# Feed-forward gate/up phase: a different choice of which product slots GpSimd computes and which VectorE computes

A Trainium2 kernel in raw Bass, reviewed for correctness before it was run.

## The reference

~~~python
import numpy as np
import jax
import jax.numpy as jnp
def _softmax(x, axis=-1):
    return jax.nn.softmax(x, axis=axis)
def _gelu(x):
    return jax.nn.gelu(x, approximate=True)
def _silu(x):
    return jax.nn.silu(x)
def _sigmoid(x):
    return jax.nn.sigmoid(x)
def _layernorm(x, axis=-1, eps=1e-05):
    m = jnp.mean(x, axis=axis, keepdims=True)
    v = jnp.var(x, axis=axis, keepdims=True)
    return (x - m) / jnp.sqrt(v + eps)
def _scatter_add(tgt, idx, src, axis=0):
    return tgt.at[idx].add(src)
def _segment_sum(src, seg, n):
    return jax.ops.segment_sum(src, seg, n)
kernel_name = 'mk_flamingo_gated_d1_seqx_r4_95a286'
def setup_inputs(seed: int=0):
    np.random.seed(seed)
    _w = jnp.asarray
    def _rec_inputs():
        import jax
        import jax.numpy as jnp
        _rk = jax.random.key(seed)
        x = 7.22e-05 + 1 * jax.random.normal(jax.random.fold_in(_rk, 1), (8, 512, 256), jnp.float32)
        _lenS = 512 - jax.random.randint(jax.random.fold_in(_rk, 7), (8,), 0, max(1, 512 // 4) + 1, jnp.int32)
        _lenS2 = 512 - jax.random.randint(jax.random.fold_in(_rk, 8), (8,), 0, max(1, 512 // 4) + 1, jnp.int32)
        _ctx_1024P = jax.random.normal(jax.random.fold_in(_rk, 11), (8, 16, 256), jnp.float32)
        _ctx_1024c = jax.random.dirichlet(jax.random.fold_in(_rk, 511), 0.3 * jnp.ones((16,), jnp.float32), (8, 512))
        _ctx_1024t = jnp.einsum('bsk,bkd->bsd', _ctx_1024c, _ctx_1024P)
        _ctx_1024t = _ctx_1024t * jax.lax.rsqrt(jnp.mean(jnp.square(_ctx_1024t)) + 1e-12) * 0.953939
        ctx_1024 = 4.13588e-05 + 0.999923 * (_ctx_1024t + 0.3 * jax.random.normal(jax.random.fold_in(_rk, 611), (8, 512, 256), jnp.float32))
        _g = jax.random.normal(jax.random.fold_in(_rk, 9001), (2, 1), jnp.float32)
        _g = jnp.sign(_g) * jnp.maximum(jnp.abs(_g), 1.0) + (_g == 0) * 1.0
        g_xattn = _g[0]
        g_ffn = _g[1]
        return (x, ctx_1024, g_xattn, g_ffn)
    x, ctx_1024, g_xattn, g_ffn = _rec_inputs()
    def _L0_xattn_setup():
        import jax, jax.numpy as jnp
        import numpy as np
        D_MODEL = 256
        NUM_HEADS = 16
        HEAD_DIM = D_MODEL // NUM_HEADS
        MAX_SEQ = 128
        def rope_tables(seq_len, dim):
            inv_freq = 1.0 / 10000.0 ** (jnp.arange(0, dim, 2, dtype=jnp.float32) / dim)
            t = jnp.arange(seq_len, dtype=jnp.float32)
            freqs = jnp.einsum('i,j->ij', t, inv_freq)
            emb = jnp.concatenate([freqs, freqs], axis=-1)
            return (jnp.cos(emb), jnp.sin(emb))
        def rotate_half(x):
            x1, x2 = jnp.split(x, 2, axis=-1)
            return jnp.concatenate([-x2, x1], axis=-1)
        key = jax.random.key(seed)
        ks = jax.random.split(key, 12)
        B, S, D = (16, 128, D_MODEL)
        s = 1.0 / np.sqrt(D)
        inp = {'query': jax.random.normal(ks[0], (B, S, D), jnp.float32), 'key': jax.random.normal(ks[1], (B, S, D), jnp.float32), 'value': jax.random.normal(ks[2], (B, S, D), jnp.float32), 'Wq': jax.random.normal(ks[3], (D, D), jnp.float32) * s, 'bq': jnp.zeros((D,), jnp.float32), 'Wk': jax.random.normal(ks[4], (D, D), jnp.float32) * s, 'bk': jnp.zeros((D,), jnp.float32), 'Wv': jax.random.normal(ks[5], (D, D), jnp.float32) * s, 'bv': jnp.zeros((D,), jnp.float32), 'Wo': jax.random.normal(ks[6], (D, D), jnp.float32) * s, 'bo': jnp.zeros((D,), jnp.float32)}
        return inp
    _L0_xattn_all = _L0_xattn_setup()
    _L0_xattn_in = {k: v for k, v in _L0_xattn_all.items() if k in ('Wq', 'bq', 'Wk', 'bk', 'Wv', 'bv', 'Wo', 'bo')}
    del _L0_xattn_all
    def _L0_ffn_setup():
        import jax, jax.numpy as jnp
        import numpy as np
        QMAX = 127.0
        def _ste_round(v):
            return v + jax.lax.stop_gradient(jnp.round(v) - v)
        def _act_fake_quant(x, clip_factor):
            scale = jax.nn.sigmoid(clip_factor) * jnp.max(jnp.abs(x)) / QMAX
            return jnp.clip(_ste_round(x / scale), -QMAX - 1.0, QMAX) * scale
        def _weight_fake_quant(w):
            scale = jnp.max(jnp.abs(w), axis=1, keepdims=True) / QMAX
            return jnp.clip(_ste_round(w / scale), -QMAX - 1.0, QMAX) * scale
        key = jax.random.key(seed)
        k1, k2, k3, k4 = jax.random.split(key, 4)
        B, S, H, I = (8, 2048, 256, 704)
        return {'x': jax.random.normal(k1, (B, S, H), dtype=jnp.float32), 'clip_x': jnp.full((1,), 4.0, dtype=jnp.float32), 'clip_down': jnp.full((1,), 4.0, dtype=jnp.float32), 'w_gate': jax.random.normal(k2, (I, H), dtype=jnp.float32) * 0.02, 'w_up': jax.random.normal(k3, (I, H), dtype=jnp.float32) * 0.02, 'w_down': jax.random.normal(k4, (H, I), dtype=jnp.float32) * 0.02}
    _L0_ffn_all = _L0_ffn_setup()
    _L0_ffn_in = {k: v for k, v in _L0_ffn_all.items() if k in ('clip_x', 'clip_down', 'w_gate', 'w_up', 'w_down')}
    del _L0_ffn_all
    return {'x': x, 'ctx_1024': ctx_1024, 'g_xattn': g_xattn, 'g_ffn': g_ffn, 'L0_xattn_Wq': _L0_xattn_in['Wq'], 'L0_xattn_bq': _L0_xattn_in['bq'], 'L0_xattn_Wk': _L0_xattn_in['Wk'], 'L0_xattn_bk': _L0_xattn_in['bk'], 'L0_xattn_Wv': _L0_xattn_in['Wv'], 'L0_xattn_bv': _L0_xattn_in['bv'], 'L0_xattn_Wo': _L0_xattn_in['Wo'], 'L0_xattn_bo': _L0_xattn_in['bo'], 'L0_ffn_clip_x': _L0_ffn_in['clip_x'], 'L0_ffn_clip_down': _L0_ffn_in['clip_down'], 'L0_ffn_w_gate': _L0_ffn_in['w_gate'], 'L0_ffn_w_up': _L0_ffn_in['w_up'], 'L0_ffn_w_down': _L0_ffn_in['w_down']}
def reference(x, ctx_1024, g_xattn, g_ffn, L0_xattn_Wq, L0_xattn_bq, L0_xattn_Wk, L0_xattn_bk, L0_xattn_Wv, L0_xattn_bv, L0_xattn_Wo, L0_xattn_bo, L0_ffn_clip_x, L0_ffn_clip_down, L0_ffn_w_gate, L0_ffn_w_up, L0_ffn_w_down):
    import jax
    import jax.numpy as jnp
    def _L0_xattn_ref(query, key, value, Wq, bq, Wk, bk, Wv, bv, Wo, bo):
        import jax, jax.numpy as jnp
        import numpy as np
        D_MODEL = 256
        NUM_HEADS = 16
        HEAD_DIM = D_MODEL // NUM_HEADS
        MAX_SEQ = 128
        def rope_tables(seq_len, dim):
            inv_freq = 1.0 / 10000.0 ** (jnp.arange(0, dim, 2, dtype=jnp.float32) / dim)
            t = jnp.arange(seq_len, dtype=jnp.float32)
            freqs = jnp.einsum('i,j->ij', t, inv_freq)
            emb = jnp.concatenate([freqs, freqs], axis=-1)
            return (jnp.cos(emb), jnp.sin(emb))
        def rotate_half(x):
            x1, x2 = jnp.split(x, 2, axis=-1)
            return jnp.concatenate([-x2, x1], axis=-1)
        B, S, D = query.shape
        H, Hd = (NUM_HEADS, HEAD_DIM)
        scale = Hd ** (-0.5)
        def proj(x, W, b):
            y = jnp.einsum('bsd,ed->bse', x, W) + b
            return y.reshape(B, S, H, Hd).transpose(0, 2, 1, 3)
        q = proj(query, Wq, bq)
        k = proj(key, Wk, bk)
        v = proj(value, Wv, bv)
        cos, sin = rope_tables(S, Hd)
        cos = cos[None, None]
        sin = sin[None, None]
        q = q * cos + rotate_half(q) * sin
        k = k * cos + rotate_half(k) * sin
        attn = jnp.einsum('bhqd,bhkd->bhqk', q, k) * scale
        attn_w = jax.nn.softmax(attn, axis=-1)
        out = jnp.einsum('bhqk,bhkd->bhqd', attn_w, v)
        out = out.transpose(0, 2, 1, 3).reshape(B, S, D)
        out = jnp.einsum('bsd,ed->bse', out, Wo) + bo
        return out
    def _L0_ffn_ref(x, clip_x, clip_down, w_gate, w_up, w_down):
        import jax, jax.numpy as jnp
        import numpy as np
        QMAX = 127.0
        def _ste_round(v):
            return v + jax.lax.stop_gradient(jnp.round(v) - v)
        def _act_fake_quant(x, clip_factor):
            scale = jax.nn.sigmoid(clip_factor) * jnp.max(jnp.abs(x)) / QMAX
            return jnp.clip(_ste_round(x / scale), -QMAX - 1.0, QMAX) * scale
        def _weight_fake_quant(w):
            scale = jnp.max(jnp.abs(w), axis=1, keepdims=True) / QMAX
            return jnp.clip(_ste_round(w / scale), -QMAX - 1.0, QMAX) * scale
        xq = _act_fake_quant(x, clip_x[0])
        gate = jnp.einsum('bsh,ih->bsi', xq, _weight_fake_quant(w_gate))
        up = jnp.einsum('bsh,ih->bsi', xq, _weight_fake_quant(w_up))
        h = _act_fake_quant(jax.nn.silu(gate) * up, clip_down[0])
        return jnp.einsum('bsi,hi->bsh', h, _weight_fake_quant(w_down))
    x = x + jnp.tanh(g_xattn[0]) * _L0_xattn_ref(_layernorm(x, axis=-1), ctx_1024, ctx_1024, L0_xattn_Wq, L0_xattn_bq, L0_xattn_Wk, L0_xattn_bk, L0_xattn_Wv, L0_xattn_bv, L0_xattn_Wo, L0_xattn_bo)
    x = x + jnp.tanh(g_ffn[0]) * _L0_ffn_ref(_layernorm(x, axis=-1), L0_ffn_clip_x, L0_ffn_clip_down, L0_ffn_w_gate, L0_ffn_w_up, L0_ffn_w_down)
    return x
_drawn_inputs = setup_inputs
def setup_inputs(seed=0):
    import zlib
    import numpy as np
    out = dict(_drawn_inputs(seed))
    spreads = {'L0_xattn_bq': (0.0, 0.673),
     'L0_xattn_bk': (0.0, 0.8),
     'L0_xattn_bv': (0.0, 0.1),
     'L0_xattn_bo': (0.0, 0.1)}
    factors = {}
    for name, (base, spread) in spreads.items():
        noise = np.random.default_rng([zlib.crc32(name.encode()), seed]).standard_normal(out[name].shape)
        drawn = base * np.exp(spread * noise) if base else spread * noise
        out[name] = jnp.asarray(drawn.astype(out[name].dtype))
    for name, factor in factors.items():
        out[name] = (out[name] * factor).astype(out[name].dtype)
    return out
~~~

## The kernel before

This version passed the check below.

Parts that the change does not touch are left out, as marked.

~~~python
from contextlib import ExitStack
import numpy as np
import concourse.bass as bass
from concourse import mybir
F32 = mybir.dt.float32
BF16 = mybir.dt.bfloat16
ALU = mybir.AluOpType
ACT = mybir.ActivationFunctionType
AX = mybir.AxisListType
B, S, D = 8, 512, 256
H, HD = 16, 16
INNER = 704
P = 128
NT = B * S // P
TPB = S // P
KC = D // P
HPU = 4
UPB = H // HPU
NU = B * UPB
TERMS_Q = (0, 0, 0, 1, 1, 2)
TERMS_K = (0, 1, 2, 0, 1, 0)
NTERM = len(TERMS_Q)
ROWS = NTERM * HD
MROWS = 2
EPS = 1e-5
QMAX = 127.0
MAGIC = 12582912.0
SCALE = HD ** -0.5
NI = INNER // P
REST = INNER - NI * P
NIC = NI + 1
NROW = 2 * NIC + KC * NIC * P // D
PAIRS = NT // 8
SLOTS = 2 * NI + 1
DMA = 16
# ... lines 36 to 50 left out
def build(nc, a, scratch, out_dram):
    top = ExitStack()
    with top:
        def sb(stack, name, shape, dt=F32):
            return stack.enter_context(nc.sbuf_tensor(name, shape, dt))
        def ps(stack, name, shape, dt=F32):
            return stack.enter_context(nc.psum_tensor(name, shape, dt))
        def sem(name):
            return top.enter_context(nc.semaphore(name))
        X = sb(top, "X", [P, NT, D])
        V = sb(top, "V", [P, NT, D])
# ... lines 62 to 79 left out
        WD = NROW - KC
# ... lines 81 to 85 left out
        LN_CONST = (0.5, 0.25, 1.0 / D, EPS, -0.5)
# ... lines 87 to 92 left out
        LN_STEPS = 9
# ... lines 94 to 127 left out
        NLOAD = 2 * NTERM * DMA
# ... lines 129 to 186 left out
        NSTORE = 3 * DMA
# ... lines 188 to 198 left out
        CONSTS = 6
# ... lines 200 to 509 left out
        NWT = 5
# ... lines 511 to 514 left out
        with nc.Block() as block:
# ... lines 516 to 713 left out
                take_max(0, -1)
                over_batches(act, body, B, True)
                take_out(B, 0)
                for hf in range(2):
                    take_attn(B, hf)
            @block.vector
            def _(dve):
                def maxima(b, g, h, qts):
                    for qt in qts:
                        n = 16 * (UPB * b + g) + 4 * h + qt
                        dve.wait_ge(mx_ready, n + 1)
                        nc.vector.tensor_reduce(negm[g % 2][:, h * TPB + qt:h * TPB + qt + 1], mx_ps[bank(TPB * h + qt)][:], op=ALU.max,
                                                axis=AX.X, negate=True).then_inc(mx_read, 1)
                def normalise(b, g):
                    n = UPB * b + g - 1
                    dve.wait_ge(outT_ready, n)
                    src = misc_ps[:].rearrange("p (t h e) -> p t h e", t=TPB, h=HPU)
                    nc.vector.reciprocal(recip[:], src[:, :, :, HD]).then_inc(recip_ready, 1)
                    dve.wait_ge(recip_ready, n)
                    og = (g - 2) % UPB
                    dst = attn[:, :, og * HPU * HD:(og + 1) * HPU * HD].rearrange("p t (h d) -> p t h d", d=HD)
                    nc.vector.tensor_tensor(dst, src[:, :, :, 0:HD], recip[:].unsqueeze(3).broadcast_to([P, TPB, HPU, HD]), ALU.mult)\
                        .then_inc(attn_ready, 1)
                def residual(b, hf):
                    dve.wait_ge(wo_ready, 2 * (b - 1) + hf + 1)
                    dve.wait_ge(xb_ready, b)
                    xt = X[:, bass.ds(TPB * (b - 1) + 2 * hf, 2), :]
                    src = tail_ps[hf] if is_tail(b) else misc_ps[:]
                    nc.vector.tensor_tensor(xt, src.rearrange("p (t d) -> p t d", t=2), xt, ALU.add).then_inc(x1_ready, 1)
                def x1_statistics(b, hf):
                    dve.wait_ge(x1_ready, 2 * (b - 1) + hf + 1)
                    for t in range(2):
                        T = TPB * (b - 1) + 2 * hf + t
                        nc.vector.bn_stats(stats[:, bass.ds(T, 1), :].rearrange("p o s -> p (o s)"),
                                           X[:, bass.ds(T, 1), :].rearrange("p o d -> p (o d)")).then_inc(stats_ready[1], 1)
                def x1_normalise(b):
                    dve.wait_ge(ln_ready[1], b + 1)
                    for t in range(TPB):
                        T = TPB * b + t
                        nc.vector.tensor_scalar(V[:, bass.ds(T, 1), :].rearrange("p o d -> p (o d)"), X[:, bass.ds(T, 1), :].rearrange("p o d -> p (o d)"),
                                                mean[:, bass.ds(T, 1)], rstd[:, bass.ds(T, 1)], ALU.subtract, ALU.mult).then_inc(xn_done, 1)
                def x1_largest(b):
                    dve.wait_ge(xn_done, TPB * (b + 1))
                    nc.vector.tensor_reduce(xmax[:, bass.ds(b, 1)], V[:, bass.ds(TPB * b, TPB), :], op=ALU.max, axis=AX.XY, apply_absolute_value=True)
                def body(b):
                    for g in range(UPB):
                        mb, mg = (b, g + 2) if g < 2 else (b + 1, g - 2)
                        ahead = not (is_last(b) and g >= 2)
                        for kt in range(TPB):
                            if ahead:
                                maxima(mb, mg, kt, (0, 1))
                            if kt == 0 and not (is_first(b) and g < 2):
                                normalise(b, g)
                            if kt == 2 and g >= 2 and not is_first(b):
                                residual(b, g - 2)
                            if ahead:
                                maxima(mb, mg, kt, (2, 3))
                            if kt == 3 and g >= 2 and not is_first(b):
                                x1_statistics(b, g - 2)
                            if g == 1 and kt == 2 and beyond_second(b):
                                x1_largest(b - 2)
                            if is_last(b) and g >= 2 and 4 * (g - 2) + kt < NWT:
                                keep_weights(4 * (g - 2) + kt)
                            if is_last(b) and g == 3 and kt == 1:
                                dve.wait_ge(ds_ready, 1)
                                nc.vector.tensor_scalar(dscale[:], mx_ps[1][:, 0:D], tanhg[:, 1:2], None, ALU.mult).then_inc(ds_read, 1)
                pieces = [(wgT[:].rearrange("p c (i q) -> p (c i) q", q=P), 0, 12), (wuT[:].rearrange("p c (i q) -> p (c i) q", q=P), 12, 24),
                          (wdT[:].rearrange("p i (c q) -> p (i c) q", q=P), 24, 36)]
                def keep_weights(n):
                    dve.wait_ge(wT_ready, n + 1)
                    for dst, lo, hi in pieces:
                        s0, s1 = max(lo, 8 * n), min(hi, 8 * n + 8)
                        if s0 < s1:
                            last = nc.vector.tensor_copy(dst[:, s0 - lo:s1 - lo, :], mx_bf[n % 2][:, s0 - 8 * n:s1 - 8 * n, :])
                    last.then_inc(wT_kept, 1)
                for c in range(KC):
                    nc.vector.tensor_scalar(bv_rep[:, c, :], onesf[:], bv_col[:, c:c + 1], None, ALU.mult).then_inc(bv_ready, 1)
                nc.vector.tensor_scalar(woT[:], wo_raw[:], tanhg[:, 0:1], None, ALU.mult).then_inc(bv_ready, 1)
                for h in range(HPU):
                    maxima(0, 0, h, range(TPB))
                dve.wait_ge(wobv_ready, 1)
                nc.vector.tensor_tensor(bo_b[:], misc_ps[:, 0:D], bo_raw[:], ALU.add).then_inc(bo_ready, 1)
                for h in range(HPU):
                    maxima(0, 1, h, range(TPB))
                dve.wait_ge(bo_ready, 1)
                nc.vector.tensor_scalar(bo_b[:], bo_b[:], tanhg[:, 0:1], None, ALU.mult).then_inc(bo_ready, 1)
                for c in range(KC):
                    nc.vector.tensor_scalar(diag[:, c, :], ident[:], wscale[:, WD + c:WD + c + 1], None, ALU.mult).then_inc(diag_ready, 1)
                body(0)
                body(1)
                with dve.Fori(2, B - 1) as b:
                    body(b)
                body(B - 1)
                normalise(B, 0)
                normalise(B, 1)
                x1_normalise(B - 2)
                x1_largest(B - 2)
                for hf in range(2):
                    residual(B, hf)
                    x1_statistics(B, hf)
                x1_normalise(B - 1)
                x1_largest(B - 1)
            @block.gpsimd
            def _(pool):
                for i in range(2):
                    nc.gpsimd.memset(v_u[i][:, :, :, HD:32], 0.0).then_inc(v_blank, 1)
                pool.wait_ge(v_blank, 2)
                for i in range(2):
                    nc.gpsimd.memset(v_u[i][:, :, :, HD:HD + 1], 1.0).then_inc(v_blank, 1)
                def split_max(b, g):
                    u = UPB * b + g
                    pool.wait_ge(mx_read, 16 * u + 16)
                    if not (is_first(b) and g < 2):
                        pool.wait_ge(maxT_ready, u - 1)
                    nc.gpsimd.tensor_tensor(msplit[g % 2][:, 0, :], negm[g % 2][:], onesf[:, 0:HPU * TPB], ALU.mult).then_inc(msplit_step, 1)
                    pool.wait_ge(msplit_step, u + 1)
                    nc.gpsimd.tensor_tensor(msplit[g % 2][:, 1, :], negm[g % 2][:], msplit[g % 2][:, 0, :], ALU.subtract).then_inc(msplit_ready, 1)
                def unit_values(b, g):
                    u = UPB * b + g
                    if not (is_first(b) and g < 2):
                        pool.wait_ge(pv_done, TPB * (u - 1))
                    src = V[:, bass.ds(TPB * b, TPB), g * HPU * HD:(g + 1) * HPU * HD].rearrange("p t (h d) -> p t h d", d=HD)
                    nc.gpsimd.tensor_copy(v_u[g % 2][:, :, :, 0:HD], src).then_inc(v_unit, 1)
                def body(b):
                    for g in range(UPB):
                        if not (is_last(b) and g == 3):
                            nb, ng = (b, g + 1) if g < 3 else (b + 1, 0)
                            split_max(nb, ng)
                            unit_values(nb, ng)
                        if g == 0 and beyond_second(b):
                            ln_moments(nc.gpsimd, pool, 1, b - 2)
                            ln_power(pool, 1, b - 2)
                            x1_normalise(b - 2)
                        if g == 2:
                            for t in range(TPB):
                                xt = X[:, bass.ds(TPB * b + t, 1), :].rearrange("p o d -> p (o d)")
                                last = nc.gpsimd.tensor_tensor(xt, xt, bo_b[:], ALU.add)
                            last.then_inc(xb_ready, 1)
                def x1_normalise(b):
                    pool.wait_ge(ln_ready[1], b + 1)
                    tiles = bass.ds(TPB * b, TPB)
                    m, s = (v[:, tiles].unsqueeze(2).broadcast_to([P, TPB, D]) for v in (mean, rstd))
                    nc.gpsimd.tensor_tensor(V[:, tiles, :], X[:, tiles, :], m, ALU.subtract).then_inc(xn_step, 1)
                    pool.wait_ge(xn_step, b + 1)
                    nc.gpsimd.tensor_tensor(V[:, tiles, :], V[:, tiles, :], s, ALU.mult).then_inc(xn_done, TPB)
                pool.wait_ge(v_blank, 4)
                unit_values(0, 0)
                split_max(0, 0)
                for i in range(2 * NIC):
                    nc.gpsimd.tensor_scalar(wf[:, i, :], wf[:, i, :], winv[:, i:i + 1], MAGIC, ALU.mult, ALU.add)
                for c in range(KC):
                    last = nc.gpsimd.tensor_scalar(wd[:, c, :], wd[:, c, :], winv[:, WD + c:WD + c + 1], MAGIC, ALU.mult, ALU.add)
                last.then_inc(w_step, 1)
                pool.wait_ge(w_step, KC + 2)
                nc.gpsimd.tensor_scalar(wfq[:], wf[:], -MAGIC, 1.0, ALU.add, ALU.mult).then_inc(w_int, 1)
                pool.wait_ge(bo_ready, 2)
                body(0)
                body(1)
                with pool.Fori(2, B - 1) as b:
                    body(b)
                body(B - 1)
                for b in (B - 2, B - 1):
                    ln_moments(nc.gpsimd, pool, 1, b)
                    ln_power(pool, 1, b)
        psB.close()
        stB.close()
        mid.close()
        hmax = sb(top, "hmax", [P, PAIRS * SLOTS])
        amax = sb(top, "amax", [P, 2])
        gmax = sb(top, "gmax", [P, 2])
        ascale = sb(top, "ascale", [P, 2])
        ainv = sb(top, "ainv", [P, 2])
        gscale = sb(top, "gscale", [P, 2 * NIC])
        hst = sb(top, "hst", [P, PAIRS * SLOTS, 512])
        stD = ExitStack()
        wf_flat = wf[:].rearrange("p r n -> p (r n)")
        sil = [wf_flat[:, 512 * i:512 * (i + 1)] for i in range(3)]
        upb = [wf_flat[:, 512 * (3 + i):512 * (4 + i)] for i in range(2)]
        xq = [sb(stD, f"xq{i}", [P, 4, D], BF16) for i in range(2)]
        xqT = [sb(stD, f"xqT{i}", [P, KC, 512], BF16) for i in range(2)]
        psD = ExitStack()
        g_ps = [ps(psD, f"g_ps{i}", [P, 512]) for i in range(3)]
        u_ps = [ps(psD, f"u_ps{i}", [P, 512]) for i in range(3)]
        xqT_ps = ps(psD, "xqT_ps", [P, KC, 512], BF16)
        amax_ready = sem("amax_ready")
        gmax_ready = sem("gmax_ready")
        ascale_step = sem("ascale_step")
        ascale_ready = sem("ascale_ready")
        xs_ready = sem("xs_ready")
        xr_ready = sem("xr_ready")
        xq_ready = sem("xq_ready")
        xqT_ready = sem("xqT_ready")
        xqT_kept = sem("xqT_kept")
        gu_ready = sem("gu_ready")
        sil_ready = sem("sil_ready")
        upb_ready = sem("upb_ready")
        hv_ready = sem("hv_ready")
        hg_ready = sem("hg_ready")
        hmax_ready = sem("hmax_ready")
        SLOT = [(0, c) for c in range(NI)] + [(None, NI)] + [(1, c) for c in range(NI)]
        BY_POOL = (1, 4, 7, 9)
        NPOOL = len(BY_POOL)
        NDVE = SLOTS - NPOOL
        def before(p, s, n):
            return (p, s - n) if s >= n else (p - 1, s - n + SLOTS)
        def ring_user(p, s):
            return before(p, s, 3 if s >= SLOTS % 3 else 2)
        def wait_product(eng, p, s):
            if s in BY_POOL:
                eng.wait_ge(hg_ready, NPOOL * p + BY_POOL.index(s) + 1)
            else:
                eng.wait_ge(hv_ready, NDVE * p + sum(t not in BY_POOL for t in range(s + 1)))
        def no_slot(p):
            return isinstance(p, int) and p < 0
        def over_pairs(eng, body, peel_last=False):
            body(0)
            with eng.Fori(1, PAIRS - 1 if peel_last else PAIRS) as p:
                body(p)
            if peel_last:
                body(PAIRS - 1)
        def last_pair(p):
            return isinstance(p, int) and p == PAIRS - 1
        with nc.Block() as block:
            @block.tensor
            def _(pe):
                def transpose_chunk(p, k):
                    n = 2 * p + k
                    pe.wait_ge(xq_ready, n + 1)
                    wait_if(pe, xqT_kept, n)
                    for kc in range(KC):
                        for t in range(4):
                            last = nc.tensor.transpose(xqT_ps[:, kc, t * P:(t + 1) * P], xq[k][:, t, kc * P:(kc + 1) * P], identb[:])
                    last.then_inc(xqT_ready, 1)
                def body(p):
                    for s, (ck, c) in enumerate(SLOT):
                        if s == 0:
                            pe.wait_ge(xqT_kept, 2 * p + 1)
                        if s == NI:
                            pe.wait_ge(xqT_kept, 2 * p + 2)
                        up, us = ring_user(p, s)
                        if not no_slot(up):
                            pe.wait_ge(sil_ready, SLOTS * up + us + 1)
                            if us in BY_POOL:
                                pe.wait_ge(upb_ready, NPOOL * up + BY_POOL.index(us) + 1)
                            else:
                                wait_product(pe, up, us)
                        r = s % 3
                        for dst, w in ((g_ps[r], wgT), (u_ps[r], wuT)):
                            if ck is None:
                                for k in range(2):
                                    lo = NI * P + k * REST
                                    for kc in range(KC):
                                        last = nc.tensor.matmul(dst[k * REST:(k + 1) * REST, :], w[:, kc, lo:lo + REST], xqT[k][:, kc, :],
                                                                start=(kc == 0), stop=(kc == KC - 1))
                            else:
                                for kc in range(KC):
                                    last = nc.tensor.matmul(dst[:], w[:, kc, c * P:(c + 1) * P], xqT[ck][:, kc, :],
                                                            start=(kc == 0), stop=(kc == KC - 1))
                        last.then_inc(gu_ready, 1)
                        if s == 1:
                            transpose_chunk(p, 1)
                        if s == 7 and not last_pair(p):
                            transpose_chunk(p + 1, 0)
                transpose_chunk(0, 0)
                over_pairs(pe, body, True)
            @block.scalar
            def _(act):
                def scale_chunk(p, k):
                    x = V[:, bass.ds(8 * p + 4 * k, 4), :]
                    nc.scalar.activation(x, x, ACT.Copy, bias=MAGIC, scale=ainv[:, 0:1]).then_inc(xs_ready, 1)
                def keep_chunk(p, k):
                    act.wait_ge(xqT_ready, 2 * p + k + 1)
                    nc.scalar.activation(xqT[k][:], xqT_ps[:], ACT.Copy).then_inc(xqT_kept, 1)
                def body(p):
                    for s, (ck, c) in enumerate(SLOT):
                        act.wait_ge(gu_ready, SLOTS * p + s + 1)
                        up, us = ring_user(p, s)
                        if not no_slot(up):
                            wait_product(act, up, us)
                        nc.scalar.activation(sil[s % 3], g_ps[s % 3][:], ACT.Silu, scale=gscale[:, c:c + 1]).then_inc(sil_ready, 1)
                        if s in BY_POOL:
                            j = BY_POOL.index(s)
                            if not (isinstance(p, int) and p == 0 and j < 2):
                                act.wait_ge(hg_ready, NPOOL * p + j - 1)
                            nc.scalar.activation(upb[j % 2], u_ps[s % 3][:], ACT.Copy, scale=gscale[:, NIC + c:NIC + c + 1]).then_inc(upb_ready, 1)
                        if s == 1:
                            keep_chunk(p, 1)
                        if not last_pair(p):
                            if s == 0:
                                scale_chunk(p + 1, 0)
                            if s == 6:
                                scale_chunk(p + 1, 1)
                            if s == 7:
                                keep_chunk(p + 1, 0)
                act.wait_ge(ascale_ready, 1)
                for k in range(2):
                    scale_chunk(0, k)
                keep_chunk(0, 0)
                over_pairs(act, body, True)
            @block.vector
            def _(dve):
                def clip_above(p, k):
                    n = 2 * p + k
                    dve.wait_ge(xs_ready, n + 1)
                    if not (isinstance(p, int) and p == 0):
                        dve.wait_ge(xqT_ready, n - 1)
                    nc.vector.tensor_scalar(xq[k][:], V[:, bass.ds(8 * p + 4 * k, 4), :], MAGIC, QMAX, ALU.subtract, ALU.min)\
                        .then_inc(xr_ready, 1)
                def clip_below(p, k):
                    dve.wait_ge(xr_ready, 2 * p + k + 1)
                    nc.vector.tensor_scalar(xq[k][:], xq[k][:], -QMAX - 1.0, None, ALU.max).then_inc(xq_ready, 1)
                def largest(p, s):
                    n = SLOTS * p + s
                    wait_product(dve, p, s)
                    nc.vector.tensor_reduce(hmax[:, bass.ds(n, 1)], hst[:, bass.ds(n, 1), :].rearrange("p o t -> p (o t)"), op=ALU.max,
                                            axis=AX.X, apply_absolute_value=True).then_inc(hmax_ready, 1)
                PREPARE = ((2, clip_above, 0), (3, clip_below, 0), (8, clip_above, 1), (9, clip_below, 1))
                def body(p):
                    for s, (ck, c) in enumerate(SLOT):
                        if s not in BY_POOL:
                            n = SLOTS * p + s
                            dve.wait_ge(sil_ready, n + 1)
                            nc.vector.scalar_tensor_tensor(hst[:, bass.ds(n, 1), :].rearrange("p o t -> p (o t)"), u_ps[s % 3][:],
                                                           gscale[:, NIC + c:NIC + c + 1], sil[s % 3], ALU.mult, ALU.mult).then_inc(hv_ready, 1)
                        if not last_pair(p):
                            for at, clip, k in PREPARE:
                                if s == at:
                                    clip(p + 1, k)
                        bp, bs = before(p, s, 3)
                        if not no_slot(bp):
                            largest(bp, bs)
                nc.vector.tensor_reduce(amax[:, 0:1], xmax[:], op=ALU.max, axis=AX.X).then_inc(amax_ready, 1)
                dve.wait_ge(gmax_ready, 1)
                nc.vector.tensor_scalar(ascale[:, 0:1], gmax[:, 0:1], clips[:, 0:1], None, ALU.mult).then_inc(ascale_step, 1)
                dve.wait_ge(ascale_step, 1)
                nc.vector.tensor_scalar(gscale[:], wscale[:, 0:2 * NIC], ascale[:, 0:1], None, ALU.mult)
                nc.vector.reciprocal(ainv[:, 0:1], ascale[:, 0:1]).then_inc(ascale_ready, 1)
                for k in range(2):
                    clip_above(0, k)
                    clip_below(0, k)
                over_pairs(dve, body, True)
                for s in range(SLOTS - 3, SLOTS):
                    largest(PAIRS - 1, s)
                dve.wait_ge(hmax_ready, PAIRS * SLOTS)
                nc.vector.tensor_reduce(amax[:, 1:2], hmax[:], op=ALU.max, axis=AX.X).then_inc(amax_ready, 1)
            @block.gpsimd
            def _(pool):
                def body(p):
                    for s in range(SLOTS):
                        if s in BY_POOL:
                            j = BY_POOL.index(s)
                            pool.wait_ge(upb_ready, NPOOL * p + j + 1)
                            nc.gpsimd.tensor_tensor(hst[:, bass.ds(SLOTS * p + s, 1), :].rearrange("p o t -> p (o t)"), upb[j % 2], sil[s % 3],
                                                    ALU.mult).then_inc(hg_ready, 1)
                pool.wait_ge(amax_ready, 1)
                nc.gpsimd.partition_all_reduce(gmax[:, 0:1], amax[:, 0:1], P, bass.bass_isa.ReduceOp.max).then_inc(gmax_ready, 1)
                over_pairs(pool, body, True)
                pool.wait_ge(amax_ready, 2)
                nc.gpsimd.partition_all_reduce(gmax[:, 1:2], amax[:, 1:2], P, bass.bass_isa.ReduceOp.max)
        psD.close()
        stD.close()
        stE = ExitStack()
        v_flat = V[:].rearrange("p t d -> p (t d)")
        hq_even = sb(stE, "hq_even", [P, SLOTS, 512], BF16)
        hq = [hq_even[:], v_flat[:, 2048:2048 + SLOTS * 256].bitcast(BF16).rearrange("p (s n) -> p s n", n=512)]
        y1 = [v_flat[:, 512 * i:512 * (i + 1)].rearrange("p (t d) -> p t d", t=2) for i in range(2)]
        y2 = [v_flat[:, 512 * (2 + i):512 * (3 + i)].rearrange("p (t d) -> p t d", t=2) for i in range(2)]
        psE = ExitStack()
        y_ps = [ps(psE, f"y_ps{i}", [P, 2, D]) for i in range(4)]
        e_step = sem("e_step")
        e_scaled = sem("e_scaled")
        hs_ready = sem("hs_ready")
        hr_ready = sem("hr_ready")
        hq_ready = sem("hq_ready")
        GROUPS = [(s, min(s + 2, SLOTS)) for s in range(0, SLOTS, 2)]
        NG = len(GROUPS)
        def group_of(s):
            return next(j for j, (lo, hi) in enumerate(GROUPS) if s < hi)
        y_ready = sem("y_ready")
        y1_ready = sem("y1_ready")
        y2_ready = sem("y2_ready")
        out_done = [sem(f"out_done{i}") for i in range(2)]
        def over_pairs_2(eng, body):
            body(0, 0)
            body(1, 1)
            with eng.Fori(1, PAIRS // 2) as pp:
                for odd in range(2):
                    body(2 * pp + odd, odd)
        with nc.Block() as block:
            @block.vector
            def _(dve):
                nc.vector.tensor_scalar(ascale[:, 1:2], gmax[:, 1:2], clips[:, 1:2], None, ALU.mult).then_inc(e_step, 1)
                dve.wait_ge(e_step, 1)
                nc.vector.reciprocal(ainv[:, 1:2], ascale[:, 1:2]).then_inc(e_scaled, 1)
                nc.vector.tensor_scalar(dscale[:], dscale[:], ascale[:, 1:2], None, ALU.mult).then_inc(e_step, 1)
                dve.wait_ge(e_step, 2)
                def scale_out(p, m):
                    n = 4 * p + m
                    dve.wait_ge(y_ready, n + 1)
                    if not (isinstance(p, int) and p == 0 and m < 2):
                        dve.wait_ge(y2_ready, n - 1)
# ... lines 1115 to 1206 left out
def kernel(x, ctx_1024, g_xattn, g_ffn, L0_xattn_Wq, L0_xattn_bq, L0_xattn_Wk, L0_xattn_bk, L0_xattn_Wv, L0_xattn_bv,
# ... lines 1208 to 1220 left out
    for name, value in flat.items():
        value = np.ascontiguousarray(value)
        arrays[f"in_{name}"] = value
        aps[name] = nc.dram_tensor(f"in_{name}", value.shape, mybir.dt.from_np(value.dtype), kind="ExternalInput").ap()
    scratch = nc.dram_tensor("qk_parts", (3, 4, P, B * S), BF16, kind="Internal").ap()
    out = nc.dram_tensor("out", (B * S, D), F32, kind="ExternalOutput").ap()
# ... lines 1227 to 1230 left out
~~~

## The change

Each pair of token chunks yields eleven slots of silu(gate) * up. Four of them are multiplied on GpSimd from an SBUF copy made by ScalarE, and seven on VectorE straight from PSUM. The change moves the GpSimd slots from (1, 4, 7, 9) to (0, 3, 6, 8), so that GpSimd starts with the first slot of each pair and finishes earlier. Counts per pair stay at 4 and 7, and every wait is derived from `BY_POOL`.

~~~diff
--- before.py
+++ after.py
@@ -910,9 +910,9 @@
         hv_ready = sem("hv_ready")
         hg_ready = sem("hg_ready")
         hmax_ready = sem("hmax_ready")
         SLOT = [(0, c) for c in range(NI)] + [(None, NI)] + [(1, c) for c in range(NI)]
-        BY_POOL = (1, 4, 7, 9)
+        BY_POOL = (0, 3, 6, 8)
         NPOOL = len(BY_POOL)
         NDVE = SLOTS - NPOOL
         def before(p, s, n):
             return (p, s - n) if s >= n else (p - 1, s - n + SLOTS)
~~~

## The check

The check is the build for the chip, then a run in the instruction-level simulator with its race detector on. The run must end, and the outputs must be finite and agree with the reference within bounds. The ways it can end:

A. it passes
B. a data race: two accesses to the same memory (SBUF, PSUM or DRAM) that nothing orders, a PSUM bank conflict among them
C. a semaphore race: a wait that different increments can meet, or an increment or clear that is not ordered with a wait and can change what the wait sees
D. deadlock or hang: instructions wait on each other for ever, whether the build finds the cycle, the simulator stops, or the run times out
E. NaN or inf turns up in an output or on the way
F. wrong values: finite, but they differ from the reference by more than the check allows
G. a read of memory that was never written or still holds another tile's data, or an access out of bounds
H. the build refuses the kernel: no space, an operand or instruction that the hardware rules do not allow, or a check of the builder such as low-precision accumulation
I. the chip stops the program with an error

## The review, before the run

**Constants.** NI = 5, SLOTS = 11, PAIRS = 4, NPOOL = 4, NDVE = 7. The rings `sil`, `g_ps` and `u_ps` are indexed by `s % 3` and restart with every pair.

**Ring predecessors, the riskiest place.** `ring_user` steps back 3 if `s >= SLOTS % 3`, which is 2, and otherwise steps back 2.
- s=0 gives (p-1, 9), and 9 % 3 = 0, which is right.
- s=1 gives (p-1, 10), and 10 % 3 = 1, which is right.
- s=2 gives (p-1, 10), but ring entry 2 was last used by (p-1, 8).
- s>=3 gives (p, s-3), which is right.

For s=2 the wait therefore names a later slot than the true user. That is enough only when slots 8 and 10 are multiplied by the same engine. With (1, 4, 7, 9) both belonged to VectorE, so `hv_ready >= 7p` covered slot 8. With (0, 3, 6, 8), slot 8 belongs to GpSimd and slot 10 to VectorE.

**`sil[2]` at (p, 2), p >= 1.** ScalarE writes it with the `ACT.Silu` instruction. GpSimd reads it for (p-1, 8) in `upb[j % 2], sil[s % 3]` and then raises `hg_ready` to 4p. Paths that could order the two:
- ScalarE's ring wait at (p, 2) is `hv_ready >= 7(p-1)+7 = 7p`.
- ScalarE's `hg_ready` wait at (p, 0), j=0, is `NPOOL * p + j - 1 = 4p-1`. That is slot 6 of the previous pair, one short.
- The wait for 4p comes at (p, 3), j=1, after the write.
- `gu_ready` from TensorE: TensorE never waits on `hg_ready`. It takes `upb_ready` for GpSimd slots and `hv_ready` for the others.
- VectorE does wait for `hg_ready >= 4p`, in `largest(p-1, 8)` at (p, 0). That follows the slot-10 product which lifts `hv_ready` to 7p. Its last earlier GpSimd wait is for slot 6, at (p-1, 9).
- `keep_chunk(p, 1)` through `xqT_ready` and `xq_ready` leads to `clip_below`, issued at (p-1, 9), which is also too early.

No path reaches `hg_ready = 4p`. The read at (0, 8) and the write at (1, 2) are unordered, and the same holds for each later pair. GpSimd would have to lag about four slots for values to change, so the output is probably right in practice. A race detector that goes by semaphores should still report it.

**`u_ps[2]`, `g_ps[2]` at (p, 2).** The last readers are ScalarE's Silu and Copy for (p-1, 8). TensorE waits for `sil_ready >= 11p`, raised by ScalarE's slot 10, after both in that engine's in-order stream. Safe.

**Other ring entries.** s=0 waits for slot 9 with `hv_ready >= 7(p-1)+6`. s=3, 6 and 9 follow slots 0, 3 and 6 through `upb_ready` on TensorE and `hg_ready` on ScalarE. s=4, 5, 7, 8 and 10 follow VectorE slots. All hold.

**`upb` ring.** There are four uses per pair, and `j % 2` continues across pairs. The wait 4p+j-1 is exactly the use two back. Safe.

**`hst`, `hmax`.** Each slot has its own row, and `largest` waits for the engine that wrote it. Safe.

**Counts.** `hg_ready` rises 4 per pair and `hv_ready` 7. `sum(t not in BY_POOL ...)` gives 6 at slot 9 and 7 at slot 10. Each has a single producer.

**Deadlock.** In its pair body GpSimd waits only for `upb_ready`. ScalarE's waits point at earlier slots, and VectorE's wait at (p, 0) is on finished work upstream. No cycle.

**Operands, numerics.** GpSimd touches only SBUF. Shapes, dtypes and the arithmetic per slot are unchanged. No new uninitialised read.

**Least trust:** `ring_user` for s=2, used by `wait_product(act, up, us)`.

A 8%, B 86%, C 1%, D 1%, E 0.5%, F 2%, G 1%, H 0.5%, I 0%.

Forecast: B.

## The result

The version failed with a data race.

~~~text
RaceCondition: Single-core race (core 0)
WRITE(wf) without proper synchronization with prior op READ(wf) which is Pool instruction #339, but this WRITE is only synchronized with Pool instructions through #338.
Prior Instruction I-5829 :  PL TensorTensor wait:S[upb_ready]>=4 out=[dt.float32@hst_set+4096:[[22528, 128], [1, 512]]] in=[dt.float32@wf_set+2048:[[4608, 128], [1, 512]], dt.float32@wf_set+1024:[[4608, 128], [1, 512]]] op=AluOpType.mult  update:S[hg_ready]++1
Current Instruction I-5328 : ACT Activation wait:S[hv_ready]>=R[Activation_tmp_5314] out=[dt.float32@wf_set+1024:[[4608, 128], [1, 512]]] in=[dt.float32@g_ps2_set:[[512, 128], [1, 512]], 0, dt.float32@gscale_set+2:[[12, 128], [1, 1]], 0] func=ActivationFunctionType.Silu  update:S[sil_ready]++1
~~~

## The repair

A later version passed the same check. Against the failing version:

~~~diff
--- before.py
+++ after.py
@@ -905,19 +905,19 @@
         xqT_ready = sem("xqT_ready")
         xqT_kept = sem("xqT_kept")
         gu_ready = sem("gu_ready")
         sil_ready = sem("sil_ready")
         upb_ready = sem("upb_ready")
         hv_ready = sem("hv_ready")
         hg_ready = sem("hg_ready")
         hmax_ready = sem("hmax_ready")
         SLOT = [(0, c) for c in range(NI)] + [(None, NI)] + [(1, c) for c in range(NI)]
-        BY_POOL = (0, 3, 6, 8)
+        BY_POOL = (1, 3, 5, 7, 9)
         NPOOL = len(BY_POOL)
         NDVE = SLOTS - NPOOL
         def before(p, s, n):
             return (p, s - n) if s >= n else (p - 1, s - n + SLOTS)
         def ring_user(p, s):
             return before(p, s, 3 if s >= SLOTS % 3 else 2)
         def wait_product(eng, p, s):
             if s in BY_POOL:
                 eng.wait_ge(hg_ready, NPOOL * p + BY_POOL.index(s) + 1)
~~~

## Why

**The lines.** `sil` has three entries, indexed by `s % 3`, and the index restarts with each pair of eleven slots. Before ScalarE overwrites an entry it waits for the product named by `ring_user`, whose rule is `3 if s >= SLOTS % 3 else 2`.

`SLOTS % 3` is 2, so slot 2 takes the step of 3. `before(p, 2, 3)` then yields (p-1, 10). But 10 % 3 is 1, and the entry that slot 2 overwrites, `sil[2]`, was last read by the product of (p-1, 8).

The wait on slot 10 covers slot 8 only if one engine makes both products in order. With `BY_POOL = (1, 4, 7, 9)` both were VectorE's. With `BY_POOL = (0, 3, 6, 8)` slot 8 is GpSimd's and slot 10 is still VectorE's. The wait counts `hv_ready`, while the read it should cover raises `hg_ready`.

**The message, counted out.** The prior instruction writes `hst_set+4096`, and 4096 / 512 = 8, so it is slot 8 of pair 0. Its inputs are `wf_set+2048`, which is `upb[1]` (j = 3), and `wf_set+1024`, which is `sil[2]`. Its `upb_ready` wait of 4 is 4·0 + 3 + 1.

The current instruction is a Silu from `g_ps2_set` into `wf_set+1024`. `gscale_set+2` means c = 2, which fits slot 2 or slot 8. The register-held wait places it in the loop.

It is slot 2 at p = 1. By slot 8 of that trip ScalarE has already passed the ring wait at slot 3, which is `hg_ready` 4·1 + 1 = 5, and that covers the read.

At (1, 2) the most ScalarE has waited for on `hg_ready` is 4·1 + 0 − 1 = 3, from the `upb` wait at (1, 0). Its `hv_ready` wait of 7 brings no more, because VectorE's last GpSimd wait before the slot-10 product is `largest(0, 6)`, also 3. Three products end with slot 6. That fits "only synchronized with Pool instructions through #338", with slot 8's product as #339.

**The repair.** Its single changed line sets `BY_POOL = (1, 3, 5, 7, 9)`. Slots 8 and 10 are both VectorE's again. `NDVE` is 6, so the wait at (p, 2) is `hv_ready` 6p, which slot 8's product must precede in VectorE's order. The unordered pair is gone, so this orders the access rather than hiding it.

The fifth GpSimd slot is not what removes the race, since the earlier four-slot choice also passed. An odd count does break the alternation of `upb`: j = 4 and the next pair's j = 0 both use `upb[0]`, and the `upb` wait there is only 5p − 1. The ring wait at (p, 0) names slot 9, a GpSimd slot, and requires 5p, so that reuse is ordered too.

**What stays open.** `ring_user` still names slot 10 for slot 2. A set that puts slot 8 on GpSimd and slot 10 on VectorE exposes it again unless another wait before (p, 2) covers slot 8, as the ring wait at (p, 0) would if slot 9 were GpSimd's too. Naming the true user directly, with a step of 5 at s = 2 so that it gives (p-1, 8), should allow the failing set (not run). The run stopped at the first race, so it does not show whether others followed, nor whether any value would have changed.

## On a chip

Nothing in the code orders the GpSimd read and the ScalarE write on a chip either, and the Trainium skill, "Trainium Architecture — The Big Picture", calls unsynchronised concurrent access to the same memory a real hazard between independent engines. If GpSimd lagged far enough, it would multiply slot 8 of one pair by the Silu values of slot 2 of the next, giving finite wrong values without an error. Whether it ever lags that far is not shown.

## The review in hindsight

The review was right, and the tool named the pair of accesses it had predicted: "The read at (0, 8) and the write at (1, 2) are unordered".

The deciding step was to evaluate `ring_user` for every small s and compare each result with `s % 3`. That showed that s = 2 names slot 10 while the entry belongs to slot 8. The review then asked what had made this harmless before, and found the condition in the set itself: "only when slots 8 and 10 are multiplied by the same engine".

It also closed the indirect paths with numbers. The count 4p − 1 from the `upb` wait at (p, 0) is the 3 that the tool's "through #338" reflects.

One small omission: it says, correctly, that the `upb` wait for 4p comes at (p, 3), j = 1. The ring wait for slot 0, 4p + 1, comes earlier in that same slot. Both fall after the write at (p, 2), so the forecast is unaffected. The remark that GpSimd must lag about four slots is an estimate that no run tested.

## What to carry to other kernels

When work moves between engines, recheck every wait that names a later step than the true last user. Such a wait needs something that orders the true last user before the named step, often one in-order engine that does both, so the index helper can stay untouched and still become wrong. When a ring's length does not divide the trip's slot count, evaluate the predecessor formula for each of the first few slots and compare the result's ring entry with the one being overwritten. Then count, per semaphore, the largest value the writer has actually waited for.
